# A change to a kernel

A Trainium2 kernel in raw Bass. Each change is traced through the code before it is run; then its result is given, and at the end why.

## The inputs

The reference program's inputs, by name, type and shape:

~~~text
L0_attn_hidden: float32 [4, 512, 256]
L0_attn_time_decay: float32 [256]
L0_attn_time_first: float32 [256]
L0_attn_time_mix_key: float32 [1, 1, 256]
L0_attn_time_mix_value: float32 [1, 1, 256]
L0_attn_time_mix_receptance: float32 [1, 1, 256]
L0_attn_Wk: float32 [256, 256]
L0_attn_Wv: float32 [256, 256]
L0_attn_Wr: float32 [256, 256]
L0_attn_Wo: float32 [256, 256]
L0_ffn_w_router: float32 [16, 256]
L0_ffn_w_gate: float32 [16, 256, 256]
L0_ffn_w_up: float32 [16, 256, 256]
L0_ffn_w_down: float32 [16, 256, 256]
~~~

## The kernel

This version passes the check below. Parts that the changes do not touch are left out, as marked.

~~~python
import concourse.bass as bass
from concourse import mybir
from contextlib import ExitStack
BATCH, SEQ, D = 4, 512, 256
E, TOPK = 16, 4
P = 128
C = D // P
TOK = BATCH * SEQ
T = TOK // P
TB = SEQ // P
ROWS = TOK * TOPK
UNIT = 2 * P
NEED = ROWS // UNIT
FIRST = NEED + 1
BLOCKS = -(-(E - 2) // 2)
NP = FIRST + 2 * BLOCKS
NT = 2 * NP
HALF = NEED // (BATCH * C)
LN_EPS = 1e-5
NEG_INF = -1e38
assert NEED % 2 == 0 and HALF == 4 and C == 2
def rwkv_times_moe(nc, x_in, vec_in, wkT_in, wvT_in, wrT_in, woT_in, wrouT_in, wgu_in, wd_in, out):
    f32, i32 = mybir.dt.float32, mybir.dt.int32
    f16 = mybir.dt.float16
    ALU = mybir.AluOpType
    ACT = mybir.ActivationFunctionType
    X = mybir.AxisListType.X
    xn_rows = nc.dram_tensor("xn_rows", [TOK, D], f32, kind="Internal").ap()
    y_rows = nc.dram_tensor("y_rows", [ROWS, D], f32, kind="Internal").ap()
    x_v = x_in.rearrange("b (t p) d -> p b t d", p=P)
    out_order = lambda a: a.rearrange("b (t p) d -> p (b t) d", p=P)
    out_v = out_order(out)
    xn_v = xn_rows.rearrange("(b t p) d -> p b t d", p=P, t=TB)
    y_v = y_rows.rearrange("(s t p) d -> p t s d", p=P, t=T)
    ctx = ExitStack()
    with ctx:
        def sb(name, shape, dt=f32):
            return ctx.enter_context(nc.sbuf_tensor(name, shape, dt))
        def sem(name):
            return ctx.enter_context(nc.semaphore(name))
        wdn = sb("wdn", [P, C, E, D])
        rows = sb("rows", [P, TOPK * T * D])
        y4 = rows[:, :].rearrange("p (s t n) -> p t s n", t=T, s=TOPK)
        wgu = rows[:, (TOPK - 1) * T * D:(TOPK - 1) * T * D + 2 * C * 2 * D].rearrange("p (b c n) -> p b c n", b=2, c=C)
        kT = sb("kT", [P, C, TOK])
        vT = sb("vT", [P, C, TOK])
        rT = sb("rT", [P, C, TOK])
        woT = sb("woT", [P, C, D])
        ident = sb("ident", [P, P])
        vec = sb("vec", [P, 5 * C])
        decay = sb("decay", [P, C])
        tok_idx = sb("tok_idx", [P, NT], i32)
        dst_idx = sb("dst_idx", [P, NT], i32)
        unit_expert = sb("unit_expert", [1, NP], i32)
        used = sb("used", [1, 6], i32)
        slot_done = sb("slot_done", [1, 2 * (TOPK - 1)], i32)
        coef4 = sb("coef4", [P, T, TOPK])
        XG = 4
        LAG = 6
        e_idx = sb("e_idx", [P, 2 * LAG], i32)
        XNT = C * BATCH * (SEQ + 1)
        MIXN = C * SEQ
        arena = sb("arena", [P, XNT + 6 * MIXN + 3 * C * D])
        at = [0]
        def carve(n):
            at[0] += n
            return arena[:, at[0] - n:at[0]]
        xnT = carve(XNT).rearrange("p (c b s) -> p c b s", c=C, b=BATCH)
        mix = [[carve(MIXN).rearrange("p (c s) -> p c s", c=C) for _ in range(3)] for _ in range(2)]
        wT = [carve(C * D).rearrange("p (c n) -> p c n", c=C) for _ in range(3)]
        at[0] = 0
        xg_own = carve(2 * 2 * D).rearrange("p (b j n) -> p b j n", b=2, j=2)
        xTg = carve(2 * C * UNIT).rearrange("p (b c t) -> p b c t", b=2, c=C)
        sg = carve(2 * C * UNIT).rearrange("p (b n) -> p b n", b=2)
        xg_mid = carve(2 * 2 * D).rearrange("p (b j n) -> p b j n", b=2, j=2)
        hT = carve(2 * C * UNIT).rearrange("p (b h t) -> p b h t", b=2, h=C)
        ysb = carve(2 * 2 * D).rearrange("p (b j n) -> p b j n", b=2, j=2)
        wkv_at = at[0]
        mrun = carve(SEQ + 1)
        num = carve(SEQ + 1)
        den = carve(SEQ + 1)
        args = carve(4 * SEQ).rearrange("p (a s) -> p a s", a=4)
        ta = carve(SEQ)
        tb = carve(SEQ)
        assert at[0] - wkv_at >= T * D
        acc = arena[:, wkv_at:wkv_at + T * D].rearrange("p (t n) -> p t n", t=T)
        xg = [xg_own[:, 0], xg_own[:, 1], xg_mid[:, 0], xg_mid[:, 1]]
        assert len(xg) == XG
        wrou = sb("wrou", [P, C, E])
        x_sb = rT[:, :, :].rearrange("p c (t n) -> p (c t) n", n=D)
        LATE = 7 * D - P // 2
        late = sb("late", [P, LATE])
        lgT = vT[0:E, 1, :].rearrange("e (b s) -> e b s", b=BATCH)
        scr_of, scr_at, scr_end = [rows[:, 0:T * D]], [0], [T * D]
        def scratch(*shape):
            n = 1
            for s in shape:
                n *= s
            v = scr_of[0][:, scr_at[0]:scr_at[0] + n]
            scr_at[0] += n
            assert scr_at[0] <= scr_end[0]
            if len(shape) == 1:
                return v
            names = "abc"[:len(shape)]
            return v.rearrange(f"p ({' '.join(names)}) -> p {' '.join(names)}", **dict(zip(names, shape)))
        stats = scratch(T, 6)
        mv = scratch(T, 2)
        veps, rstd, nbias = (scratch(T) for _ in range(3))
        mhalf = scratch(TB)
        cgt = scratch(T)
        gt, eq, pre, pos, lg = (scratch(T, E) for _ in range(5))
        ntile, base_row, ones16 = (scratch(E) for _ in range(3))
        ntilei = scratch(E).bitcast(i32)
        m8, k8 = (scratch(T, 8) for _ in range(2))
        ntr = scratch(E).bitcast(i32)
        posi, prowi = (scratch(T, TOPK).bitcast(i32) for _ in range(2))
        before, ones = (scratch(P // 2).bitcast(f16) for _ in range(2))
        tdiag, tcol, ended = scratch(E)[0:E], scratch(1)[0:E], scratch(NT // 2).bitcast(f16)[0:E, 0:NP]
        scr_of[0], scr_at[0], scr_end[0] = late, 0, LATE
        prob, slot, keep, z = (scratch(T, E) for _ in range(4))
        sel_flat = scratch(T * E // 2).bitcast(f16)
        sel = sel_flat.rearrange("p (t e) -> p t e", t=T)
        rsum, rinv, wsum, winv = (scratch(T) for _ in range(4))
        ptile, prow = scratch(T * TOPK // 2).bitcast(f16), scratch(T, TOPK)
        val = scratch(2, T)
        iota_row = scratch(P)
        iota16 = scratch(P // 2).bitcast(f16)
        iota_rows16 = scratch(NT // 2).bitcast(f16)
        unmix = scratch(3 * C)
        srow = scratch(TOPK)
        padv = scratch(1)
        padt = scratch(NT)
        endi, endp = scratch(TOPK)[0:1].bitcast(i32), scratch(2, TOPK - 1)[0:1].bitcast(i32)
        tend = scratch(E)
        behind, endf = scratch(TOPK - 1), scratch(TOPK)[0:1]
        dve_slots = lambda t: 2 + t % 2
        RING = 4
        ohA = sb("ohA", [P, RING, TOPK, NT], f16)
        ohB = sb("ohB", [P, RING, TOPK, P], f16)
        late_prod, eqs = (mix[0][w].rearrange("p c (u n) -> p (c u) n", n=TOPK * E) for w in range(2))
        wsel, coef = (mix[0][2][:, 0, n * T * E:(n + 1) * T * E].rearrange("p (t n) -> p t n", t=T) for n in range(2))
        flat_ohA = ohA[:, :, :, :].rearrange("p r s n -> p (r s n)").bitcast(f32)
        signed, token, odd, high = (flat_ohA[:, n * NT:(n + 1) * NT] for n in range(4))
        xre = [kT[:, n % C, (n // C) * SEQ:(n // C + 1) * SEQ].rearrange("p (t n) -> p t n", n=D) for n in range(T // 2)]
        ps = ctx.enter_context(nc.psum_tensor("ps", [P, 8, 512], f32))
        B_XT, B_G, B_HT, B_Y, B_R = 0, 1, 5, 6, 7
        XT_BANK, Y_BANK = [B_XT, B_HT], [B_Y, B_R]
        LAST_Y_BANK = [(Y_BANK[FIRST % 2], B_XT), (Y_BANK[(FIRST - 1) % 2], B_HT)]
        XN_BANK = [(B_XT, B_Y), (B_HT, B_G + 3)]
        S_BANK = [B_G, B_G + 1, B_G + 2, B_G + 3, B_XT, B_HT, B_R, B_Y]
        ADDED, SUMMED, QUARTERS = range(4), range(4, T // 2), 4
        logits = ps[:, B_R, 0:T * E].rearrange("p (t e) -> p t e", t=T)
        LG_BANK = [B_G, B_G + 1, B_G, B_G + 2]
        prefix = ps[:, B_Y, 0:(T + 1) * E].rearrange("p (t e) -> p t e", t=T + 1)
        totals = prefix[:, T, :]
        table = [ps[:, B_HT, 0:NT], ps[:, B_XT, 0:NT]]
        x_in_s = [sem(f"x_in{b}") for b in range(BATCH)]
        route_in, proj_in, wo_in = sem("route_in"), sem("proj_in"), sem("wo_in")
        wgu_loaded, wdn_in = [sem(f"wgu_loaded{i}") for i in range(2)], sem("wdn_in")
        xn_stored = sem("xn_stored")
        consts = sem("consts")
        N_CONSTS = 14
        var_ready, rstd_ready, nbias_ready = sem("var_ready"), sem("rstd_ready"), sem("nbias_ready")
        lg_psum, lg_ready, lg_copied = sem("lg_psum"), sem("lg_ready"), sem("lg_copied")
        unmix_ready, shift_ready = sem("unmix_ready"), sem("shift_ready")
        xn_ready = [sem(f"xn_ready{b}") for b in range(BATCH)]
        xnt_psum, xnt_ready = sem("xnt_psum"), sem("xnt_ready")
        zcol = sem("zcol")
        mix_ready = sem("mix_ready")
        decay_ready = sem("decay_ready")
        proj_psum, proj_out = sem("proj_psum"), sem("proj_out")
        logits_ready, z_ready, ez_ready = sem("logits_ready"), sem("z_ready"), sem("ez_ready")
        sel_ready, count_ready = sem("sel_ready"), sem("count_ready")
        digits_ready = sem("digits_ready")
        ohA_ready, ohB_ready, oh_used = sem("ohA_ready"), sem("ohB_ready"), sem("oh_used")
        slots_known, weights_ready = sem("slots_known"), sem("weights_ready")
        ended_ready, ended_psum, experts_ready = sem("ended_ready"), sem("ended_psum"), sem("experts_ready")
        index_ready, dst_ready = sem("index_ready"), sem("dst_ready")
        pool_turn, ei_ready = sem("pool_turn"), sem("ei_ready")
        xg_in = [sem(f"xg_in{i}") for i in range(XG)]
        y_out = [sem(f"y_out{i}") for i in range(2)]
        xt_psum, xt_ready = sem("xt_psum"), sem("xt_ready")
        gate_psum, up_psum, sg_ready, h_ready = sem("gate_psum"), sem("up_psum"), sem("sg_ready"), sem("h_ready")
        y_psum, y_ready = sem("y_psum"), sem("y_ready")
        last_y_psum, last_y_ready = sem("last_y_psum"), sem("last_y_ready")
        args_ready, exps_ready = sem("args_ready"), sem("exps_ready")
        wkv_ready = sem("wkv_ready")
        dve_step, pool_step = sem("dve_step"), sem("pool_step")
        y_in = [sem(f"y_in{i}") for i in range(TOPK - 2)]
        y_third_in = [sem(f"y_third_in{i}") for i in range(QUARTERS)]
        y_last_in = [sem(f"y_last_in{i}") for i in range(T // 2)]
        xre_in = sem("xre_in")
        acc_ready, silu_ready, s_psum, ffn_times_s, res_ready = (
            sem("acc_ready"), sem("silu_ready"), sem("s_psum"), sem("ffn_times_s"), sem("res_ready"))
        out_stored, added_ready = sem("out_stored"), sem("added_ready")
        def wait(eng, s, value):
            if not isinstance(value, int) or value > 0:
                eng.wait_ge(s, value)
        def units_used(eng):
            return (eng.value_load(used[0:1, 0:1], min_val=NEED // 2, max_val=NP // 2),
                    eng.value_load(used[0:1, 1:2], min_val=FIRST - LAG, max_val=NP - LAG))
        def optional(eng, blocks, body):
            def level(k):
                if k < BLOCKS:
                    with eng.If(blocks > NEED // 2 + k):
                        body(FIRST + 2 * k)
                        body(FIRST + 2 * k + 1)
                        level(k + 1)
            level(0)
        block = ctx.enter_context(nc.Block())
        @block.sync
        def _(sp):
            for b in range(BATCH):
                sp.dma_start(x_sb[:, b * TB:(b + 1) * TB, :], x_v[:, b]).then_inc(x_in_s[b], 16)
            sp.dma_start(woT[:, :, :], woT_in.rearrange("(c p) n -> p c n", p=P)).then_inc(wo_in, 16)
            for b in range(BATCH):
                sp.wait_ge(xn_ready[b], TB)
                sp.dma_start(xn_v[:, b], x_sb[:, b * TB:(b + 1) * TB, :]).then_inc(xn_stored, 16)
            sp.dma_start(wdn[:, :, :, :].rearrange("p c e n -> p (c e n)"), wd_in).then_inc(wdn_in, 16)
            sp.wait_ge(slots_known, 3)
            def reload(b):
                sp.wait_ge(wkv_ready, C * (b + 1))
                for n in range(C * b, C * (b + 1)):
                    sp.dma_start(xre[n], out_order(x_in)[:, 2 * n:2 * n + 2, :]).then_inc(xre_in, 16)
            for b in range(BATCH - 1):
                reload(b)
            counts = [sp.value_load(slot_done[0:1, n:n + 1], min_val=1, max_val=32 * (NP // 2 + 1))
                      for n in range(2 * (TOPK - 1))]
            scattered = [sp.value_load(used[0:1, 3 + par:4 + par], min_val=32 * (NEED // 2), max_val=32 * (NP // 2 + 1))
                         for par in range(2)]
            for s in range(TOPK - 1):
                if s == TOPK - 2:
                    reload(BATCH - 1)
                for par in range(2):
                    sp.wait_ge(y_out[par], counts[2 * s + par])
                if s < TOPK - 2:
                    sp.dma_start(y4[:, :, s, :], y_v[:, :, s, :]).then_inc(y_in[s], 16)
                else:
                    for q in range(QUARTERS):
                        tt = slice(q * TB, (q + 1) * TB)
                        sp.dma_start(y4[:, tt, s, :], y_v[:, tt, s, :]).then_inc(y_third_in[q], 16)
            sp.wait_ge(last_y_psum, 2 * 2)
            for par in range(2):
                sp.wait_ge(y_out[par], scattered[par])
            for n in range(T // 2):
                sp.dma_start(y4[:, 2 * n:2 * n + 2, TOPK - 1, :], y_v[:, 2 * n:2 * n + 2, TOPK - 1, :]).then_inc(y_last_in[n], 16)
            for n in range(T // 2):
                if n in ADDED:
                    sp.wait_ge(added_ready, n + 1)
                else:
                    sp.wait_ge(res_ready, n - SUMMED[0] + 1)
                sp.dma_start(out_v[:, 2 * n:2 * n + 2, :], acc[:, 2 * n:2 * n + 2, :]).then_inc(out_stored, 16)
            sp.wait_ge(out_stored, 16 * (T // 2))
        @block.gpsimd
        def _(pool):
            done = [0]
            def link(ins):
                done[0] += 1
                ins.then_inc(pool_step, 1)
                pool.wait_ge(pool_step, done[0])
            link(pool.memset(ident[:, :], 0.0))
            pool.affine_select(out=ident[:, :], in_=ident[:, :], compare_op=ALU.not_equal, fill=1.0,
                               base=0, pattern=[[-1, P]], channel_multiplier=1).then_inc(consts, 1)
            pool.memset(mhalf, -0.5).then_inc(consts, 1)
            link(pool.memset(keep, 1.0))
            pool.memset(keep[:, :, 0:1], 0.0).then_inc(consts, 1)
            pool.memset(ones, 1.0).then_inc(consts, 1)
            pool.memset(ones16, 1.0).then_inc(consts, 1)
            link(pool.memset(before, 1.0))
            pool.affine_select(out=before, in_=before, compare_op=ALU.is_gt, fill=0.0,
                               base=0, pattern=[[1, P]], channel_multiplier=-1).then_inc(consts, 1)
            for dst, pattern, base, chan in ((iota_row, [[1, P]], 0, 0), (iota16, [[1, P]], 0, 0),
# ... lines 273 to 294 left out
            def wait_alone(s, value):
                wait(pool, s, value)
                if not isinstance(value, int):
                    pool.sem_inc(pool_turn, 1)
            def gather(i):
                wait(pool, xt_psum, i - XG + 1)
                for j in range(2):
                    pool.indirect_dma_start(out=xg[i % XG][:, j, :], out_offset=None, in_=xn_rows,
                                            in_offset=bass.IndirectOffsetOnAxis(ap=tok_idx[:, 2 * i + j:2 * i + j + 1], axis=0)
                                            ).then_inc(xg_in[i % XG], 16)
            def scatter(i, par, idx, n):
                wait_alone(y_ready, i + 1)
                for j in range(2):
                    pool.indirect_dma_start(out=y_rows, in_=ysb[:, par, j, :], in_offset=None,
                                            out_offset=bass.IndirectOffsetOnAxis(ap=idx[:, n + j:n + j + 1], axis=0),
                                            bounds_check=last_row, oob_is_err=False).then_inc(y_out[par], 16)
            last_row = pool.to_reg(ROWS - 1)
            def step(i):
                gather(i)
                if i == LAG:
                    pool.wait_ge(dst_ready, 1)
                if i >= LAG:
                    scatter(i - LAG, (i - LAG) % 2, dst_idx, 2 * (i - LAG))
# ... lines 318 to 323 left out
            optional(pool, blocks, step)
            first = pool.value_load(used[0:1, 2:3], min_val=2 * (FIRST - LAG), max_val=2 * (NP - LAG))
            pool.tensor_copy(e_idx[:, :], dst_idx[:, bass.ds(first, 2 * LAG)]).then_inc(ei_ready, 1)
            pool.wait_ge(ei_ready, 1)
            for n in range(LAG - 2):
# ... lines 329 to 341 left out
        def _(act):
# ... lines 343 to 346 left out
            def load_expert(i):
                wait(act, up_psum, i - 1)
                expert = act.value_load(unit_expert[0:1, i:i + 1], min_val=0, max_val=E - 1)
                act.dma_start(wgu[:, i % 2].rearrange("p c n -> p (c n)"),
                              wgu_in[bass.ds(expert, 1)].rearrange("a p n -> p (a n)")).then_inc(wgu_loaded[i % 2], 16)
            def normalise(b):
                act.wait_ge(nbias_ready, b + 1)
                for t in range(b * TB, (b + 1) * TB):
                    nc.scalar.activation(x_sb[:, t, :], x_sb[:, t, :], ACT.Identity,
                                         bias=nbias[:, t:t + 1], scale=rstd[:, t:t + 1]).then_inc(xn_ready[b], 1)
            def evac_xnt(b):
                for c in range(C):
                    act.wait_ge(xnt_psum, C * b + c + 1)
                    nc.scalar.copy(xnT[:, c, b, 1:SEQ + 1], ps[:, XN_BANK[b % 2][c], :]).then_inc(xnt_ready, 1)
            def shifted(b, w):
                act.wait_ge(xnt_ready, C * (b + 1))
                if b == 0:
                    act.wait_ge(zcol, 1)
                    act.wait_ge(unmix_ready, 1)
                if b >= 2:
                    act.wait_ge(proj_psum, ((b - 2) * 3 + w + 1) * C)
                for c in range(C):
                    ins = nc.scalar.activation(mix[b % 2][w][:, c, :], xnT[:, c, b, 0:SEQ], ACT.Copy,
                                               scale=unmix[:, w * C + c:w * C + c + 1])
                ins.then_inc(shift_ready, 1)
# ... lines 372 to 385 left out
            for b in range(BATCH):
                for w in range(3):
                    for c in range(C):
                        n = (b * 3 + w) * C + c
                        act.wait_ge(proj_psum, n + 1)
                        dst = (kT, vT, rT)[w][:, c, b * SEQ:(b + 1) * SEQ]
                        src = ps[:, B_G + n % 4, :]
                        if w == 2 and n < 3 * C:
# ... lines 394 to 407 left out
            def next_expert(i, blocks=None):
                if i < FIRST:
                    load_expert(i)
                else:
                    with act.If(blocks > NEED // 2 + (i - FIRST) // 2):
                        load_expert(i)
            def evac_x(i):
                act.wait_ge(xt_psum, i + 1)
                wait(act, up_psum, i - 1)
                nc.scalar.copy(xTg[:, i % 2].rearrange("p c t -> p (c t)"), ps[:, XT_BANK[i % 2], :]).then_inc(xt_ready, 1)
            def silu(i, par):
                act.wait_ge(gate_psum, i + 1)
                wait(act, h_ready, i - 1)
                nc.scalar.activation(sg[:, par], ps[:, B_G + 2 * par, :], ACT.Silu).then_inc(sg_ready, 1)
            def evac_y(i, par, scattered):
                act.wait_ge(y_psum, i + 1)
                wait(act, y_out[par], scattered)
                nc.scalar.copy(ysb[:, par].rearrange("p j n -> p (j n)"), ps[:, Y_BANK[par], :]).then_inc(y_ready, 1)
            def step(i, blocks=None):
                evac_x(i)
                if i > 0:
                    if i <= NEED and (i - 1) % HALF == 1:
                        piece = (i - 1) // HALF
                        act.wait_ge(args_ready, piece + 1)
                        nc.scalar.activation(args, args, ACT.Exp).then_inc(exps_ready, 1)
                    silu(i - 1, (i - 1) % 2)
                    if i + 1 < NP:
                        next_expert(i + 1, blocks)
                if i > 1:
                    evac_y(i - 2, i % 2, 32 * ((i - 2) // 2))
# ... lines 438 to 454 left out
        def _(pe):
            def product(dst, lhsT, rhs):
                for c in range(C):
                    ins = nc.tensor.matmul(dst, lhsT(c), rhs(c), start=(c == 0), stop=(c == C - 1))
                return ins
            def transpose_xn(b):
                for c in range(C):
                    wait(pe, xnt_ready, C * (b - 2) + c + 1)
                    for t in range(TB):
                        if c == 0:
                            pe.wait_ge(xn_ready[b], t + 1)
                        ins = nc.tensor.transpose(ps[:, XN_BANK[b % 2][c], t * P:(t + 1) * P],
                                                  x_sb[:, b * TB + t, c * P:(c + 1) * P], ident[:, :])
                    ins.then_inc(xnt_psum, 1)
            def route(b):
                pe.wait_ge(xnt_ready, C * (b + 1))
                if b == 2:
                    pe.wait_ge(lg_ready, 1)
                product(ps[0:E, LG_BANK[b], :], lambda c: wrou[:, c, :], lambda c: xnT[:, c, b, 1:SEQ + 1]).then_inc(lg_psum, 1)
            def logits_back(b):
                pe.wait_ge(lg_ready, b + 1)
                if b > 0:
                    pe.wait_ge(lg_copied, b)
                for t in range(TB):
                    ins = nc.tensor.transpose(logits[:, b * TB + t, :], lgT[:, b, t * P:(t + 1) * P], ident[0:E, 0:E])
                ins.then_inc(logits_ready, 1)
# ... lines 481 to 494 left out
            def project(b, between=lambda n: None):
                for w in range(3):
                    pe.wait_ge(mix_ready, b * 3 + w + 1)
                    for c in range(C):
                        n = (b * 3 + w) * C + c
                        wait(pe, proj_out, n - 3)
                        product(ps[:, B_G + n % 4, :], lambda h: wT[w][:, h, c * P:(c + 1) * P],
                                lambda h: mix[b % 2][w][:, h, :]).then_inc(proj_psum, 1)
                        between(w * C + c)
            def count_rows(b):
                pe.wait_ge(sel_ready, b + 1)
                for t in range(b * TB, (b + 1) * TB):
                    later = T - t
                    nc.tensor.matmul(prefix[:, t + 1:, :], ones, sel[:, t, :].unsqueeze(1).to_broadcast([P, later, E]),
                                     start=(t == 0), stop=False)
                    ins = nc.tensor.matmul(prefix[:, t, :], before, sel[:, t, :], start=False, stop=(t == T - 1))
                if b == BATCH - 1:
                    ins.then_inc(count_ready, 1)
            def between0(n):
                if n == 0:
                    logits_back(BATCH - 1)
                    count_rows(0)
                    count_rows(1)
                if n == 1:
                    count_rows(2)
                if n == 2:
                    count_rows(3)
            def count_ended():
                pe.wait_ge(ended_ready, 1)
                nc.tensor.matmul(ps[0:1, B_R, 0:NP], ones[0:E, 0:1], ended, start=True, stop=True).then_inc(ended_psum, 1)
            placed = [0]
            def place_rows(tiles):
                for t in range(placed[0], placed[0] + tiles):
                    pe.wait_ge(ohA_ready, t + 1)
                    pe.wait_ge(ohB_ready, t + 1)
                    for s in range(TOPK):
                        ins = nc.tensor.matmul(table[1 - s // 2], ohB[:, t % RING, s], ohA[:, t % RING, s],
                                               start=(t == 0 and s % 2 == 0), stop=(t == T - 1 and s % 2 == 1))
                    ins.then_inc(oh_used, 1)
                placed[0] += tiles
# ... lines 535 to 540 left out
            def transpose_x(i):
                pe.wait_ge(xg_in[i % XG], 32 * (i // XG + 1))
                wait(pe, xt_ready, i - 1)
                for c in range(C):
                    for j in range(2):
                        ins = nc.tensor.transpose(ps[:, XT_BANK[i % 2], (c * 2 + j) * P:(c * 2 + j + 1) * P],
                                                  xg[i % XG][:, j, c * P:(c + 1) * P], ident[:, :])
                ins.then_inc(xt_psum, 1)
            def gate_up(i, par, loads):
                pe.wait_ge(xt_ready, i + 1)
                pe.wait_ge(wgu_loaded[par], loads)
                for half, free, done in ((0, sg_ready, gate_psum), (1, h_ready, up_psum)):
                    wait(pe, free, i - 1)
                    for h in range(C):
                        at_n = half * D + h * P
                        ins = product(ps[:, B_G + 2 * par + half, h * UNIT:(h + 1) * UNIT],
                                      lambda c: wgu[:, par, c, at_n:at_n + P],
                                      lambda c: xTg[:, par, c, :])
                    ins.then_inc(done, 1)
            def down_tile(bank, j, par, expert):
                return product(ps[:, bank, j * D:(j + 1) * D], lambda h: hT[:, par, h, j * P:(j + 1) * P],
                               lambda h: wdn[:, h, bass.ds(expert, 1), :].rearrange("p a n -> p (a n)"))
            def down(i, par, expert):
                pe.wait_ge(h_ready, i + 1)
                wait(pe, y_ready, i - 1)
                down_tile(Y_BANK[par], 0, par, expert)
                down_tile(Y_BANK[par], 1, par, expert).then_inc(y_psum, 1)
            def down_last(n, i, par, expert):
                pe.wait_ge(h_ready, i + 1)
                wait(pe, y_ready, i - 1)
                for j in range(2):
                    down_tile(LAST_Y_BANK[n][j], j, par, expert).then_inc(last_y_psum, 1)
            def expert_of(i):
                return pe.value_load(unit_expert[0:1, bass.ds(i, 1)], min_val=0, max_val=E - 1)
            def step(i):
                transpose_x(i)
                if i > 0:
                    gate_up(i - 1, (i - 1) % 2, 16 * ((i - 1) // 2 + 1))
                if i == 2:
                    pe.wait_ge(wdn_in, 16)
                if i > 1:
                    down(i - 2, i % 2, expert_of(i - 2))
# ... lines 583 to 596 left out
                    if S_BANK[n] in LAST_Y_BANK[m]:
                        pe.wait_ge(last_y_ready, 2 * m + LAST_Y_BANK[m].index(S_BANK[n]) + 1)
                for j in range(2):
                    t = 2 * n + j
                    ins = product(ps[:, S_BANK[n], j * D:(j + 1) * D], lambda c: rT[:, c, t * P:(t + 1) * P],
                                  lambda c: woT[:, c, :])
                ins.then_inc(s_psum, 1)
        @block.vector
        def _(dve):
            V = nc.vector
            done = [0]
            def link(ins):
                done[0] += 1
                ins.then_inc(dve_step, 1)
                dve.wait_ge(dve_step, done[0])
            def inner(a, n=E):
                return a.unsqueeze(2).to_broadcast([a.shape[0], a.shape[1], n])
            V.memset(xnT[:, :, :, 0:1], 0.0).then_inc(zcol, 1)
            dve.wait_ge(route_in, 16 * 2)
            V.tensor_scalar(unmix, vec[:, 2 * C:5 * C], -1.0, 1.0, ALU.mult, ALU.add).then_inc(unmix_ready, 1)
            for b in range(BATCH + 1):
                if b < BATCH:
                    dve.wait_ge(x_in_s[b], 16)
                    for t in range(b * TB, (b + 1) * TB):
                        ins = V.bn_stats(stats[:, t, :], x_sb[:, t, :])
                    link(ins)
                    for t in range(b * TB, (b + 1) * TB):
                        ins = V.bn_aggr(mv[:, t, :], stats[:, t, :])
                    ins.then_inc(var_ready, 1)
                if 0 < b <= 2:
                    t = slice((b - 1) * TB, b * TB)
                    dve.wait_ge(rstd_ready, b)
                    dve.wait_ge(var_ready, b)
                    V.scalar_tensor_tensor(out=nbias[:, t], in0=mv[:, t, 0], scalar=-1.0, in1=rstd[:, t],
                                           op0=ALU.mult, op1=ALU.mult).then_inc(nbias_ready, 1)
            for b in (2, 3):
                dve.wait_ge(var_ready, b + 1)
                dve.wait_ge(rstd_ready, b + 1)
                for t in range(b * TB, (b + 1) * TB):
                    ins = V.tensor_scalar(x_sb[:, t, :], x_sb[:, t, :], mv[:, t, 0:1], rstd[:, t:t + 1],
                                          ALU.subtract, ALU.mult)
                ins.then_inc(xn_ready[b], TB)
            def mixed(b, w):
                dve.wait_ge(shift_ready, b * 3 + w + 1)
                for c in range(C):
                    ins = V.scalar_tensor_tensor(out=mix[b % 2][w][:, c, :], in0=xnT[:, c, b, 1:SEQ + 1],
                                                 scalar=vec[:, (2 + w) * C + c:(2 + w) * C + c + 1],
                                                 in1=mix[b % 2][w][:, c, :], op0=ALU.mult, op1=ALU.add)
                ins.then_inc(mix_ready, 1)
            flat = lambda a: a.rearrange("p a b -> p (a b)")
            def evac_logits(b):
                dve.wait_ge(lg_psum, b + 1)
                V.tensor_copy(lgT[:, b, :], ps[0:E, LG_BANK[b], :]).then_inc(lg_ready, 1)
            def choose(b):
                tt = slice(b * TB, (b + 1) * TB)
                dve.wait_ge(logits_ready, b + 1)
                V.tensor_copy(lg[:, tt], logits[:, tt]).then_inc(lg_copied, 1)
                dve.wait_ge(lg_copied, b + 1)
                for t in range(b * TB, (b + 1) * TB):
                    ins = V.max(m8[:, t, :], lg[:, t, :])
                link(ins)
                kth = m8[:, tt, TOPK - 1]
                V.tensor_tensor(gt[:, tt], lg[:, tt], inner(kth), ALU.is_gt)
                link(V.tensor_tensor(eq[:, tt], lg[:, tt], inner(kth), ALU.is_equal))
                V.tensor_reduce(cgt[:, tt], gt[:, tt], X, ALU.add)
                link(V.tensor_tensor_scan(flat(pre[:, tt]), flat(keep[:, tt]), flat(eq[:, tt]), 0.0, ALU.mult, ALU.add))
                link(V.tensor_tensor(pre[:, tt], pre[:, tt], inner(cgt[:, tt]), ALU.add))
                link(V.scalar_tensor_tensor(out=eq[:, tt], in0=pre[:, tt], scalar=float(TOPK), in1=eq[:, tt],
                                            op0=ALU.is_le, op1=ALU.mult))
                V.tensor_tensor(sel[:, tt], gt[:, tt], eq[:, tt], ALU.add).then_inc(sel_ready, 1)
            dve.wait_ge(consts, N_CONSTS)
            dve.wait_ge(decay_ready, 1)
            V.tensor_scalar(decay[:, :], decay[:, :], -1.0, None, ALU.mult)
            evac_logits(0)
            mixed(0, 0)
            evac_logits(1)
            choose(0)
            mixed(0, 1)
            evac_logits(2)
            choose(1)
            mixed(0, 2)
            evac_logits(3)
            choose(2)
            choose(3)
            dve.wait_ge(sel_ready, BATCH)
            V.tensor_tensor(z, lg, inner(m8[:, :, 0]), ALU.subtract).then_inc(z_ready, 1)
            dve.wait_ge(count_ready, 1)
            link(V.tensor_scalar(ntilei, totals, float(UNIT - 1), None, ALU.add))
            link(V.tensor_scalar(ntr, ntilei, UNIT - 1, None, ALU.bitwise_and))
            link(V.tensor_tensor(ntile, ntilei, ntr, ALU.subtract))
            link(V.tensor_tensor_scan(tend, ones16, ntile, 0.0, ALU.mult, ALU.add))
            link(V.scalar_tensor_tensor(out=base_row, in0=tend, scalar=1.0, in1=ntile, op0=ALU.add, op1=ALU.subtract))
            link(V.tensor_tensor(pos, prefix[:, 0:T, :], base_row.unsqueeze(1).to_broadcast([P, T, E]), ALU.add))
            link(V.tensor_tensor(pos, pos, sel, ALU.mult))
            for t in range(T):
                ins = V.max(k8[:, t, :], pos[:, t, :])
            link(ins)
            link(V.tensor_scalar(posi, k8[:, :, 0:TOPK], -1.0, None, ALU.add))
            link(V.tensor_scalar(prowi, posi, P - 1, None, ALU.bitwise_and))
            V.tensor_copy(prow, prowi)
            V.tensor_tensor(ptile.rearrange("p (t s) -> p t s", t=T), posi, prowi, ALU.subtract).then_inc(digits_ready, 1)
            eq4 = eqs.rearrange("p t (s e) -> p t s e", s=TOPK)
            by_slot = lambda a: a.unsqueeze(2).to_broadcast([P, T, TOPK, E])
            def row_weights():
                dve.wait_ge(ez_ready, 1)
                dve.wait_ge(proj_psum, (BATCH - 1) * 3 * C)
                V.tensor_reduce(rsum, prob, X, ALU.add)
                link(V.tensor_tensor_scan(flat(slot), flat(keep), flat(sel), 0.0, ALU.mult, ALU.add))
                V.tensor_tensor(slot, slot, sel, ALU.mult)
                link(V.reciprocal(rinv, rsum))
                V.tensor_tensor(eq4, by_slot(slot), srow.unsqueeze(1).unsqueeze(3).to_broadcast([P, T, TOPK, E]), ALU.is_equal)
                link(V.tensor_tensor(prob, prob, inner(rinv), ALU.mult))
                link(V.tensor_tensor(wsel, prob, sel, ALU.mult))
                link(V.tensor_reduce(wsum, wsel, X, ALU.add))
                link(V.reciprocal(winv, wsum))
                link(V.tensor_tensor(coef, wsel, inner(winv), ALU.mult))
                late4 = late_prod.rearrange("p t (s e) -> p t s e", s=TOPK)
                link(V.tensor_tensor(late4, eq4, by_slot(coef), ALU.mult))
                V.tensor_reduce(coef4[:, :, :], late4, X, ALU.add).then_inc(weights_ready, 1)
            def ended_before():
                link(V.tensor_tensor(tdiag, tend[0:E, :], ident[0:E, 0:E], ALU.mult))
                link(V.tensor_reduce(tcol, tdiag, X, ALU.add))
                V.tensor_scalar(ended, iota_row[0:E, 0:NP], float(UNIT), tcol, ALU.mult, ALU.is_ge).then_inc(ended_ready, 1)
            def slots_done():
                link(V.tensor_scalar(endf, tend[0:1, E - TOPK:E], 1.0 / P, None, ALU.mult))
                link(V.scalar_tensor_tensor(out=endf[:, 0:TOPK - 1], in0=behind[0:1, :], scalar=endf[:, TOPK - 1:TOPK],
                                            in1=endf[:, 0:TOPK - 1], op0=ALU.add, op1=ALU.min))
                link(V.tensor_copy(endi, endf))
                link(V.tensor_scalar(used[:, 0:1], endi[:, TOPK - 1:TOPK], 2, None, ALU.logical_shift_right))
                V.tensor_scalar(used[:, 3:4], used[:, 0:1], 32, 32, ALU.mult, ALU.add)
                V.tensor_scalar(used[:, 4:5], used[:, 0:1], 32, None, ALU.mult)
                V.tensor_scalar(used[:, 5:6], used[:, 0:1], 32, -32, ALU.mult, ALU.add)
                link(V.tensor_scalar(used[:, 1:2], used[:, 0:1], 2, 1 - LAG, ALU.mult, ALU.add))
                V.tensor_scalar(used[:, 2:3], used[:, 1:2], 2, None, ALU.mult).then_inc(slots_known, 1)
                for par, more in ((0, 2), (1, 0)):
                    link(V.tensor_scalar(endp[:, par, :], endi[:, 0:TOPK - 1], more, None, ALU.add))
                    link(V.tensor_scalar(endp[:, par, :], endp[:, par, :], 2, None, ALU.logical_shift_right))
                    V.tensor_scalar(slot_done.rearrange("p (s a) -> p a s", a=2)[:, par, :], endp[:, par, :], 5, None,
                                    ALU.logical_shift_left).then_inc(slots_known, 1)
            def expert_of_units():
                dve.wait_ge(ended_psum, 1)
                V.tensor_scalar(unit_expert[:, :], ps[0:1, B_R, 0:NP], float(E - 1), None, ALU.min).then_inc(experts_ready, 1)
            dve.wait_ge(digits_ready, 1)
            MIX_AT = {0: (1, 0), 2: (1, 1), 4: (1, 2), 6: (2, 0), 8: (2, 1), 9: (2, 2), 11: (3, 0), 13: (3, 1)}
            for t in range(T):
                if t in MIX_AT:
                    mixed(*MIX_AT[t])
                if t == 6:
                    ended_before()
                if t == 10:
                    expert_of_units()
                if t % 2 == 0:
                    r = t % RING
                    if t >= RING:
                        dve.wait_ge(oh_used, t + 2 - RING)
                    V.tensor_tensor(ohA[:, r:r + 2].rearrange("p r s n -> p (r s) n"),
                                    iota_rows16.unsqueeze(1).to_broadcast([P, 2 * TOPK, NT]),
                                    ptile[:, t * TOPK:(t + 2) * TOPK].unsqueeze(2).to_broadcast([P, 2 * TOPK, NT]),
                                    ALU.is_equal)
                for s in range(dve_slots(t)):
                    ins = V.tensor_scalar(ohB[:, t % RING, s], iota16, prow[:, t, s:s + 1], val[:, 1 - s % 2, t:t + 1],
                                          ALU.is_equal, ALU.mult)
                ins.then_inc(ohA_ready, 1)
            dve.wait_ge(oh_used, T)
            V.tensor_scalar(high[:, :], table[1], 0.0, float(2 * TOK), ALU.not_equal, ALU.mult)
            link(V.tensor_copy(signed[:, :], table[0]))
            link(V.tensor_tensor(signed[:, :], signed[:, :], table[1], ALU.add))
            link(V.scalar_tensor_tensor(out=token[:, :], in0=signed[:, :], scalar=-1.0, in1=signed[:, :], op0=ALU.mult, op1=ALU.max))
            link(V.tensor_scalar(dst_idx[:, :], token[:, :], -1.0, None, ALU.add))
            V.tensor_scalar(tok_idx[:, :], dst_idx[:, :], TOK - 1, None, ALU.bitwise_and).then_inc(index_ready, 1)
            mixed(3, 2)
            V.tensor_scalar(padt, signed[:, :], 0.0, padv, ALU.is_equal, ALU.mult)
            link(V.tensor_scalar(odd[:, :], signed[:, :], 0.0, float(TOK), ALU.is_lt, ALU.mult))
            V.scalar_tensor_tensor(out=token[:, :], in0=token[:, :], scalar=-1.0, in1=padt, op0=ALU.add, op1=ALU.add)
            link(V.tensor_tensor(odd[:, :], odd[:, :], high[:, :], ALU.add))
            V.tensor_tensor(dst_idx[:, :], token[:, :], odd[:, :], ALU.add).then_inc(dst_ready, 1)
            slots_done()
            row_weights()
            def hidden(i, par):
                dve.wait_ge(sg_ready, i + 1)
                dve.wait_ge(up_psum, i + 1)
                wait(dve, y_psum, i - 1)
                V.tensor_tensor(hT[:, par].rearrange("p h t -> p (h t)"), sg[:, par], ps[:, B_G + 2 * par + 1, :],
                                ALU.mult).then_inc(h_ready, 1)
            def wkv(o, c, part):
                piece = o * C + c
                cols = slice(o * SEQ, (o + 1) * SEQ)
                k, v, r = kT[:, c, cols], vT[:, c, cols], rT[:, c, cols]
                w, first = decay[:, c:c + 1], vec[:, C + c:C + c + 1]
                m_old, m_new = mrun[:, 0:SEQ], mrun[:, 1:SEQ + 1]
                e_keep, e_new, o_keep, o_new = (args[:, a, :] for a in range(4))
                H = SEQ // 2
                if part == 0:
                    V.memset(mrun[:, 0:1], NEG_INF)
                    V.memset(num[:, 0:1], 0.0)
                    V.memset(den[:, 0:1], 0.0)
                    link(V.tensor_tensor_scan(m_new, w.to_broadcast([P, SEQ]), k, NEG_INF, ALU.add, ALU.max))
                elif part == 1:
                    V.scalar_tensor_tensor(out=e_keep, in0=m_old, scalar=w, in1=m_new, op0=ALU.add, op1=ALU.subtract)
                    V.tensor_tensor(e_new, k, m_new, ALU.subtract)
                    link(V.scalar_tensor_tensor(out=ta, in0=k, scalar=first, in1=m_old, op0=ALU.add, op1=ALU.max))
                elif part == 2:
                    V.tensor_tensor(o_keep, m_old, ta, ALU.subtract)
                    V.scalar_tensor_tensor(out=o_new, in0=k, scalar=first, in1=ta, op0=ALU.add,
                                           op1=ALU.subtract).then_inc(args_ready, 1)
                elif part == 3:
                    dve.wait_ge(exps_ready, piece + 1)
                    link(V.tensor_tensor(tb, e_new, v, ALU.mult))
                    link(V.tensor_tensor_scan(num[:, 1:SEQ + 1], e_keep, tb, 0.0, ALU.mult, ALU.add))
                elif part == 4:
                    V.tensor_tensor_scan(den[:, 1:SEQ + 1], e_keep, e_new, 0.0, ALU.mult, ALU.add)
                    V.tensor_tensor(ta, o_new, v, ALU.mult)
                    link(V.tensor_tensor(tb, o_keep, num[:, 0:SEQ], ALU.mult))
                elif part == 5:
                    V.tensor_tensor(ta, ta, tb, ALU.add)
                    link(V.tensor_tensor(o_keep, o_keep, den[:, 0:SEQ], ALU.mult))
                elif part == 6:
                    link(V.tensor_tensor(o_keep, o_keep, o_new, ALU.add))
                elif part == 7:
                    V.reciprocal(o_keep[:, 0:H], o_keep[:, 0:H])
                elif part == 8:
                    link(V.reciprocal(o_keep[:, H:SEQ], o_keep[:, H:SEQ]))
                elif part == 9:
                    link(V.tensor_tensor(ta, ta, o_keep, ALU.mult))
                    V.tensor_tensor(r, ta, r, ALU.mult).then_inc(wkv_ready, 1)
                    dve.wait_ge(wkv_ready, piece + 1)
            PARTS = (((0,), (1, 2)), ((), (3,)), ((4,), (5, 6)), ((7,), (8, 9)))
            def step(i):
                piece, u = divmod(i, HALF)
                for part in PARTS[u][0] if i < NEED else ():
                    wkv(piece // C, piece % C, part)
                hidden(i, i % 2)
                for part in PARTS[u][1] if i < NEED else ():
                    wkv(piece // C, piece % C, part)
            def weighted(n, k):
                for t in (2 * n, 2 * n + 1):
                    if k == 0:
                        ins = V.tensor_scalar(acc[:, t, :], y4[:, t, 0, :], coef4[:, t, 0:1], None, ALU.mult)
                    else:
                        ins = V.scalar_tensor_tensor(out=acc[:, t, :], in0=y4[:, t, k, :], scalar=coef4[:, t, k:k + 1],
                                                     in1=acc[:, t, :], op0=ALU.mult, op1=ALU.add)
                return ins
            def summed(k, groups):
                for n in groups:
                    ins = weighted(n, k)
                link(ins)
            for i in range(FIRST - 2):
                step(i)
            for part in PARTS[HALF - 1][0] + PARTS[HALF - 1][1]:
                wkv(BATCH - 1, C - 1, part)
            blocks, low = units_used(dve)
            optional(dve, blocks, lambda i: hidden(i - 2, i % 2))
            groups = range(T // 2)
            dve.wait_ge(y_in[0], 16)
            summed(0, groups)
            hidden(low + LAG - 2, FIRST % 2)
            dve.wait_ge(y_in[1], 16)
            summed(1, groups[:6])
            hidden(low + LAG - 1, (FIRST - 1) % 2)
            summed(1, groups[6:])
            for q in range(QUARTERS):
                dve.wait_ge(y_third_in[q], 16)
                summed(2, groups[2 * q:2 * q + 2])
            def gated(n):
                tt = slice(2 * n, 2 * n + 2)
                dve.wait_ge(silu_ready, n + 1)
                dve.wait_ge(s_psum, n + 1)
                V.tensor_tensor(acc[:, tt, :], acc[:, tt, :], ps[:, S_BANK[n], :].rearrange("p (t n) -> p t n", t=2),
                                ALU.mult).then_inc(ffn_times_s, 1)
            def residual(n):
                tt = slice(2 * n, 2 * n + 2)
                dve.wait_ge(ffn_times_s, n + 1)
                V.tensor_tensor(acc[:, tt, :], acc[:, tt, :], xre[n], ALU.add).then_inc(res_ready, 1)
            dve.wait_ge(xre_in, 16 * (T // 2))
            for n in groups:
                dve.wait_ge(y_last_in[n], 16)
                weighted(n, TOPK - 1).then_inc(acc_ready, 1)
                if n > 0:
                    gated(n - 1)
                if n - 2 in SUMMED:
                    residual(n - 2)
            residual(T // 2 - 2)
            gated(T // 2 - 1)
            residual(T // 2 - 1)
def kernel(**inputs):
    import numpy as np
    import concourse.bacc as bacc
    from concourse.bass_utils import run_bass_kernel_spmd
    a = {k.replace("L0_", ""): np.asarray(v) for k, v in inputs.items()}
    vecs = np.stack([a["attn_time_decay"], a["attn_time_first"], a["attn_time_mix_key"].reshape(-1),
                     a["attn_time_mix_value"].reshape(-1), a["attn_time_mix_receptance"].reshape(-1)])
    arrays = {
        "x_in": a["attn_hidden"],
        "vec_in": vecs.reshape(5, C, P).transpose(2, 0, 1).reshape(P, 5 * C),
        "wkT_in": a["attn_Wk"].T, "wvT_in": a["attn_Wv"].T, "wrT_in": a["attn_Wr"].T, "woT_in": a["attn_Wo"].T,
        "wrouT_in": a["ffn_w_router"].T,
        "wgu_in": np.stack([a["ffn_w_gate"].reshape(E, C, P, D), a["ffn_w_up"].reshape(E, C, P, D)], axis=3)
                    .transpose(0, 2, 1, 3, 4).reshape(E, P, C * 2 * D),
        "wd_in": a["ffn_w_down"].reshape(E, C, P, D).transpose(2, 1, 0, 3).reshape(P, C * E * D),
    }
    arrays = {k: np.ascontiguousarray(v) for k, v in arrays.items()}
    nc = bacc.Bacc("TRN2", target_bir_lowering=False, num_devices=1)
    args = [nc.dram_tensor(k, v.shape, mybir.dt.from_np(v.dtype), kind="ExternalInput").ap() for k, v in arrays.items()]
    out = nc.dram_tensor("out", arrays["x_in"].shape, mybir.dt.float32, kind="ExternalOutput").ap()
    rwkv_times_moe(nc, *args, out)
    r = run_bass_kernel_spmd(nc, [arrays], core_ids=[0])
    return r.results[0]["out"]
~~~

## The check

Each version is built for the chip and then run in the instruction-level simulator with its race detector on. The run must end, and the outputs must be finite and agree with the reference within bounds. A version can fail by a data race, a semaphore race, a deadlock, NaN or inf, wrong values, a read of memory that it has not written, or a refusal by the build. The simulator fills memory that was never written with NaN and refuses most reads of bytes that still belong to an earlier tile.

## Change 1, to the kernel above

~~~diff
--- before.py
+++ after.py
@@ -18,6 +18,7 @@
 HALF = NEED // (BATCH * C)
 LN_EPS = 1e-5
 NEG_INF = -1e38
+E_MAX = 1e15
 assert NEED % 2 == 0 and HALF == 4 and C == 2
 def rwkv_times_moe(nc, x_in, vec_in, wkT_in, wvT_in, wrT_in, woT_in, wrouT_in, wgu_in, wd_in, out):
     f32, i32 = mybir.dt.float32, mybir.dt.int32
@@ -79,7 +80,7 @@
         mrun = carve(SEQ + 1)
         num = carve(SEQ + 1)
         den = carve(SEQ + 1)
-        args = carve(4 * SEQ).rearrange("p (a s) -> p a s", a=4)
+        args = carve(3 * SEQ).rearrange("p (a s) -> p a s", a=3)
         ta = carve(SEQ)
         tb = carve(SEQ)
         assert at[0] - wkv_at >= T * D
@@ -784,7 +785,7 @@
                 k, v, r = kT[:, c, cols], vT[:, c, cols], rT[:, c, cols]
                 w, first = decay[:, c:c + 1], vec[:, C + c:C + c + 1]
                 m_old, m_new = mrun[:, 0:SEQ], mrun[:, 1:SEQ + 1]
-                e_keep, e_new, o_keep, o_new = (args[:, a, :] for a in range(4))
+                e_keep, e_new, e_out = (args[:, a, :] for a in range(3))
                 H = SEQ // 2
                 if part == 0:
                     V.memset(mrun[:, 0:1], NEG_INF)
@@ -792,12 +793,11 @@
                     V.memset(den[:, 0:1], 0.0)
                     link(V.tensor_tensor_scan(m_new, w.to_broadcast([P, SEQ]), k, NEG_INF, ALU.add, ALU.max))
                 elif part == 1:
+                    V.memset(e_out[:, 0:1], 0.0)
                     V.scalar_tensor_tensor(out=e_keep, in0=m_old, scalar=w, in1=m_new, op0=ALU.add, op1=ALU.subtract)
                     V.tensor_tensor(e_new, k, m_new, ALU.subtract)
-                    link(V.scalar_tensor_tensor(out=ta, in0=k, scalar=first, in1=m_old, op0=ALU.add, op1=ALU.max))
                 elif part == 2:
-                    V.tensor_tensor(o_keep, m_old, ta, ALU.subtract)
-                    V.scalar_tensor_tensor(out=o_new, in0=k, scalar=first, in1=ta, op0=ALU.add,
+                    V.scalar_tensor_tensor(out=e_out[:, 1:SEQ], in0=k[:, 1:SEQ], scalar=first, in1=m_old[:, 1:SEQ], op0=ALU.add,
                                            op1=ALU.subtract).then_inc(args_ready, 1)
                 elif part == 3:
                     dve.wait_ge(exps_ready, piece + 1)
@@ -805,19 +805,17 @@
                     link(V.tensor_tensor_scan(num[:, 1:SEQ + 1], e_keep, tb, 0.0, ALU.mult, ALU.add))
                 elif part == 4:
                     V.tensor_tensor_scan(den[:, 1:SEQ + 1], e_keep, e_new, 0.0, ALU.mult, ALU.add)
-                    V.tensor_tensor(ta, o_new, v, ALU.mult)
-                    link(V.tensor_tensor(tb, o_keep, num[:, 0:SEQ], ALU.mult))
+                    link(V.scalar_tensor_tensor(out=ta, in0=e_out, scalar=E_MAX, in1=v, op0=ALU.min, op1=ALU.mult))
                 elif part == 5:
-                    V.tensor_tensor(ta, ta, tb, ALU.add)
-                    link(V.tensor_tensor(o_keep, o_keep, den[:, 0:SEQ], ALU.mult))
+                    V.tensor_tensor(ta, ta, num[:, 0:SEQ], ALU.add)
                 elif part == 6:
-                    link(V.tensor_tensor(o_keep, o_keep, o_new, ALU.add))
+                    link(V.scalar_tensor_tensor(out=e_out, in0=e_out, scalar=E_MAX, in1=den[:, 0:SEQ], op0=ALU.min, op1=ALU.add))
                 elif part == 7:
-                    V.reciprocal(o_keep[:, 0:H], o_keep[:, 0:H])
+                    V.reciprocal(e_out[:, 0:H], e_out[:, 0:H])
                 elif part == 8:
-                    link(V.reciprocal(o_keep[:, H:SEQ], o_keep[:, H:SEQ]))
+                    link(V.reciprocal(e_out[:, H:SEQ], e_out[:, H:SEQ]))
                 elif part == 9:
-                    link(V.tensor_tensor(ta, ta, o_keep, ALU.mult))
+                    link(V.tensor_tensor(ta, ta, e_out, ALU.mult))
                     V.tensor_tensor(r, ta, r, ALU.mult).then_inc(wkv_ready, 1)
                     dve.wait_ge(wkv_ready, piece + 1)
             PARTS = (((0,), (1, 2)), ((), (3,)), ((4,), (5, 6)), ((7,), (8, 9)))
~~~

### Trace

1. The hunks, in order.
   - `E_MAX = 1e15` is added as a module constant.
   - `args` is carved with 3*SEQ columns instead of 4*SEQ, so `ta` and `tb` move down by 512 columns.
   - In `wkv`, `e_keep, e_new, o_keep, o_new` become `e_keep, e_new, e_out`.
   - Part 1 gains a memset of `e_out[:, 0:1]` and loses the linked write of `ta`.
   - Part 2 loses `o_keep`. The instruction incrementing `args_ready` now writes `e_out[:, 1:SEQ]`.
   - Part 4 has one linked `ta = min(e_out, E_MAX)*v` in place of two products.
   - Part 5 adds `num` to `ta`, with no link. Part 6 adds `den` to the clamped `e_out`. Parts 7 to 9 rename the buffer.
   - No PSUM bank or tag changes, and no semaphore is added.

2. Arena arithmetic. Before `wkv_at` come xg_own, xTg, sg, xg_mid, hT and ysb, each 1024 columns, so `wkv_at` = 6144. `mrun`, `num` and `den` take 3*513 = 1539, `args` 1536, `ta` and `tb` 1024: 4099 in all. The assert `at[0] - wkv_at >= T * D` needs 16*256 = 4096. It holds, with 3 columns to spare. The end, 10243, lies inside the arena of 4104 + 6144 + 1536 = 11784 columns.

3. New addresses: `mrun` 6144, `num` 6657, `den` 7170, `args` 7683..9219, with `e_out` at 8707..9219, `ta` 9219..9731 and `tb` 9731..10243. The earlier mix views lie at 4104 + 1024*n: `mix[1][0]` is 7176..8200, `mix[1][1]` 8200..9224 and `mix[1][2]` 9224..10248. `wT` starts at 10248, so the new layout no longer reaches it, where the old `tb` did.

4. Can a write to `ta`, `tb` or `e_out` hit `mix[1]` while the projections of batch 3 still read it? `mixed(3, 2)` is earlier on the Vector queue. The first `e_out`, `e_keep` and `e_new` writes of piece 0 are in part 1, which follows `hidden(0, 0)`, since `PARTS[0]` is `((0,), (1, 2))`. `hidden` waits `up_psum` at 1, an increment carried by a matmul of `gate_up(0)`. The PE call order between `project(3)` and the first `gate_up` is left out, but the old code wrote `e_keep`, `e_new` and `ta` in this same part 1, over `mix[1]` columns. The Trainium skill, in the TensorE page, states that matmuls complete in program order, so the increment covers earlier projections. `tb` is first written in part 3 and `ta` in part 4, later still. Part 0 touches `mrun` and one column each of `num` and `den`: 6144..6657, 6657 and 7170, unchanged addresses.

5. Does `acc` gain an overlap with a live buffer? `acc` is 6144..10240 before and after. It is first written by `summed(0, groups)`, after the last `wkv(BATCH - 1, C - 1, part)` ends on `dve.wait_ge(wkv_ready, piece + 1)`. Closed.

6. Who writes every byte that Exp reads? `activation(args, args, ACT.Exp)` reads 3*512 columns. `e_keep` and `e_new` are full 512-column writes of part 1, `e_out[:, 0:1]` is the memset and `e_out[:, 1:SEQ]` is part 2. Together 1 + 511 = 512 columns, with no hole and no overlap.

7. With the part 1 link gone, is anything in part 2 reading unfinished data? Part 2 reads `k`, `vec` and `m_old[:, 1:SEQ]`. The last was written by the scan of part 0, which is linked. It reads none of `e_keep`, `e_new` or `ta`. The count of `link` lives in `done[0]` and rises with each call, so fewer links leave no stale threshold.

8. Does `args_ready` from part 2 cover the three unlinked writes before it? ScalarE waits `args_ready` at `piece + 1`. The memset, `e_keep` and `e_new` precede the incrementing instruction on VectorE. The skill's PSUM page gives VectorE's queue as strict FIFO, and its VectorE page says that the next op does not start until the pipe has emptied, but warns that this drain is not a visibility fence for a following read on the same engine. Here the reader is another engine, behind a semaphore attached to the last of the four. Its completion is that of a 511-column operation placed after all three in the strict FIFO queue, so it covers the earlier writes. The two full-width writes were followed by two operations. Closed.

9. The loop of Exp: ScalarE runs it at i = 2, 6, ..., 30, that is pieces 0 to 7, since `(i - 1) % 4 == 1` and `i <= 32`. Vector makes `args_ready` 1 in step 0, 5 in step 16 and 8 in step 28. Part 3 of a piece waits `exps_ready` in step 4*piece + 1. Its `hidden(1, 1)` in that step needs `sg_ready` 2, while Exp for piece 0 comes before `silu(1)` on ScalarE. The counts and positions are untouched, so no cycle arises.

10. Part 3: `tb = e_new*v` linked, then the `num` scan linked. Part 4: the `den` scan is unlinked, then `ta` is linked; that wait is also behind the scan in queue order. `e_out` was awaited through `exps_ready`. The old readers of `ta` in the previous piece ended at the `wkv_ready` wait of part 9.

11. Is the unlinked `ta` write of part 5 read too early? Part 5 reads `ta` (linked) and `num` (linked). Part 6 touches only `e_out` and `den` and is linked, so its wait comes after `ta` too. The first reader is part 9, after the further link of part 8. The first-half reciprocal of part 7 is separated from part 9 by the linked second half. Closed.

12. Reuse by the next piece: part 0 rewrites `mrun` and column 0 of `num` and `den`. The last reads are part 2 for `mrun`, behind the links of part 3, and parts 5 and 6 for the others, behind the link of part 6. The part 1 memset of `e_out` follows the linked read in part 9. No hazard is left between pieces.

13. The mathematics. The old result is (exp(m-q)*num + exp(k+u-q)*v) / (exp(m-q)*den + exp(k+u-q)), q = max(k+u, m). Dividing by exp(m-q) gives (num + E*v)/(den + E), E = exp(k+u-m), which is the new form for columns 1..511. At column 0 the memset gives E = exp(0) = 1 and `num[:, 0]` = `den[:, 0]` = 0, so the result is v, as it should be. Taking column 0 from `m_old` = -1e38 would have made Exp overflow, and the slice `1:SEQ` avoids that.

14. Can E overflow in other columns? The scan keeps m_new = max(m_old + w, k), so `m_old[t]` is at least k[t-1], and the exponent is at most k[t] - k[t-1] + u. Infinity needs more than about 88, far above normalised activations through a projection of ordinary size. Above 1e15 the clamp acts in both numerator and denominator. `den` at the running scale is at least about 1 and at most about 512, so the clamped ratio differs from v by at most about 512e-15 relative to the terms. 1e15 and its reciprocal are ordinary fp32 values.

15. If k+u is far below m, E goes to 0 and the denominator is still near 1 or more, so the reciprocal is safe. The old underflow of exp(m-q) has no counterpart.

16. Operand legality: `scalar_tensor_tensor` with immediate `E_MAX`, `op0=ALU.min`, `op1=ALU.mult` or `ALU.add`, both tensors fp32 in SBUF on partitions 0..127. An immediate is fp32 on VectorE by the skill's scalar operand page. Both inputs start in the same quadrant, so the two-quadrant hang does not apply. `e_out[:, 1:SEQ]` starts at a multiple of 4 bytes. In-place outputs match their inputs exactly. No `o_keep` or `o_new` remains in `wkv`.

17. Weighing. No race, uncovered read, wrong count or illegal operand was found. The riskiest new access is Exp reading `e_out[:, 0:1]` and `e_new` after the removed link. It is closed by `.then_inc(args_ready, 1)` on the last Vector write together with `act.wait_ge(args_ready, piece + 1)`. What remains is an extreme input making E infinite before the clamp, which the bound in step 14 makes unlikely. The forecast is a pass.

Verdict before the run: it passes the check (chance of passing: 91 in 100).

### Result

The version passed the check. It also gave the right result on a Trainium2 chip.

## Why change 1 passed

A near version failed with a data race:

~~~text
RaceCondition: Single-core race (core 0)
WRITE(arena) without proper synchronization with prior op READ(arena) which is PE instruction #196, but this WRITE is only synchronized with PE instructions through #193.
Prior Instruction I-2542 :  PE Matmult wait:S[proj_out]>=18 out=[dt.float32@ps_set+1024:[[4096, 128], [1, 512]]] in=[dt.float32@arena_set+8200:[[11784, 128], [1, 512]], dt.float32@arena_set+10888:[[11784, 128], [1, 128]]] start_tensor_calc=True stop_tensor_calc=False tile_size=(128, 128) tile_position=(0, 0) 
Current Instruction I-5120 : DVE Memset out=[dt.float32@arena_set+8707:[[11784, 128], [1, 1]]] mode=Const constant=0 
~~~

From that version to this one:

~~~diff
--- before.py
+++ after.py
@@ -792,7 +792,7 @@
                     V.memset(num[:, 0:1], 0.0)
                     V.memset(den[:, 0:1], 0.0)
-                    V.memset(e_out[:, 0:1], 0.0)
                     link(V.tensor_tensor_scan(m_new, w.to_broadcast([P, SEQ]), k, NEG_INF, ALU.add, ALU.max))
                 elif part == 1:
+                    V.memset(e_out[:, 0:1], 0.0)
                     V.scalar_tensor_tensor(out=e_keep, in0=m_old, scalar=w, in1=m_new, op0=ALU.add, op1=ALU.subtract)
                     V.tensor_tensor(e_new, k, m_new, ALU.subtract)
~~~

The easiest place to break is the new memset of `e_out[:, 0:1]`. `e_out` begins at arena column 8707, inside `mix[1][1]` (8200 to 9224), which the projections of batch 3 read.

In the near version the memset stood in part 0, before `hidden(0, 0)`. Of `proj_psum`, Vector had by then waited for only `(BATCH - 1) * 3 * C` = 18 increments, which covers batches 0 to 2; its wait for `oh_used` at `T` = 16 reaches no further than the message's #193. The message's matmul waits `proj_out` at 18, so n = 21: batch 3, w = 1, c = 1. Its input is 8200 to 8712, which contains 8707. The message says that the write was synchronized with PE only through #193, while the reader is #196.

Here the memset is in part 1. `PARTS` places that after `hidden(i, i % 2)`, whose `dve.wait_ge(up_psum, i + 1)` waits on a later PE matmul. The TensorE page says that matmuls complete in program order, so this one wait covers the earlier reads. The PE call order is left out, so the printed code does not show that the wait follows batch 3; the clean run agrees with it.

The other part 0 writes lie in columns 6144 to 7170, all inside `mix[0]`; `mix[1]` starts at 7176. The wait at 18 therefore covers the projections that read those columns.

The trace in hindsight. Step 4 decided it: it placed the `e_out` write after `hidden(0, 0)` and used `up_psum` to cover the batch 3 projections. It relied on a PE call order that is left out and partly on what the old code did. The clean run supports that order.

Step 8 is false in "The two full-width writes were followed by two operations". `e_keep` is followed by two, the `e_new` write and the `e_out` write, but `e_new` by only one, the 511-column write that increments `args_ready`.

Step 17 named the Exp read as the riskiest access; the near run shows the memset's position to be the fragile one. The magnitude argument in step 14 is a guess about inputs, and the run settles it only for the tested ones.

To carry over. When an initialising write is added to a view that overlays an older buffer, compute its columns and check that the writing engine has already waited past the last read of those columns, even for a one-column memset; moving it across one wait can decide the race.
